# A change to a kernel

A Trainium2 kernel in Tile. Each change is traced through the code before it is run; then its result is given, and at the end why.

## The inputs

From the reference program:

~~~python
kernel_name = 'mk_metaformer_d4_conv_nhwc128_228c95'
~~~

The reference program's inputs, by name, type and shape:

~~~text
x: float32 [4, 64, 128, 128]
L0_conv_k_spec: float32 [1, 8, 16, 9, 2]
L0_conv_k_sw: float32 [1, 8]
L0_conv_k_sb: float32 [8]
L0_conv_q_spec: float32 [1, 8, 16, 9, 2]
L0_conv_q_sw: float32 [1, 8]
L0_conv_q_sb: float32 [8]
L0_conv_v_spec: float32 [1, 8, 16, 9, 2]
L0_conv_v_sw: float32 [1, 8]
L0_conv_v_sb: float32 [8]
L0_conv_p_spec: float32 [8, 1, 32, 17, 2]
L0_conv_p_sw: float32 [8, 1]
L0_conv_p_sb: float32 [1]
L0_conv_m1_spec: float32 [1, 1, 32, 17, 2]
L0_conv_m1_sw: float32 [1, 1]
L0_conv_m1_sb: float32 [1]
L0_conv_m2_spec: float32 [1, 1, 32, 17, 2]
L0_conv_m2_sw: float32 [1, 1]
L0_conv_m2_sb: float32 [1]
L0_conv_n1_g: float32 [1]
L0_conv_n1_b: float32 [1]
L0_conv_an_g: float32 [1]
L0_conv_an_b: float32 [1]
L0_conv_n2_g: float32 [1]
L0_conv_n2_b: float32 [1]
L0_conv_mo_g: float32 [1]
L0_conv_mo_b: float32 [1]
L0_ffn_W: float32 [128, 128]
L0_ffn_V: float32 [128, 128]
L0_ffn_gamma: float32 [128]
L0_ffn_beta: float32 [128]
L1_conv_enc_w: float32 [256, 128]
L1_conv_enc_b: float32 [256]
L1_conv_dec_w: float32 [128, 256]
L1_conv_dec_b: float32 [128]
L1_ffn_router_w: float32 [128, 8]
L1_ffn_router_b: float32 [8]
L1_ffn_expert_w: float32 [8, 128, 128]
L1_ffn_expert_b: float32 [8, 128]
L2_conv_ln_g: float32 [64]
L2_conv_ln_b: float32 [64]
L2_conv_in_proj_w: float32 [256, 64]
L2_conv_conv_w: float32 [128, 1, 4]
L2_conv_conv_b: float32 [128]
L2_conv_x_proj_w: float32 [36, 128]
L2_conv_dt_proj_w: float32 [128, 4]
L2_conv_dt_proj_b: float32 [128]
L2_conv_A_log: float32 [128, 16]
L2_conv_D: float32 [128]
L2_conv_out_proj_w: float32 [64, 128]
L2_conv_fc1_w: float32 [512, 128]
L2_conv_fc1_b: float32 [512]
L2_conv_fc2_w: float32 [128, 512]
L2_conv_fc2_b: float32 [128]
L2_ffn_W: float32 [128, 128]
L2_ffn_V: float32 [128, 128]
L2_ffn_gamma: float32 [128]
L2_ffn_beta: float32 [128]
L3_conv_gcn_weight: float32 [1024, 1024]
L3_conv_gcn_bias: float32 [1024]
L3_conv_gcn_q_w: float32 [256, 1024]
L3_conv_gcn_q_b: float32 [256]
L3_conv_gcn_k_w: float32 [256, 1024]
L3_conv_gcn_k_b: float32 [256]
L3_conv_gcn_v_w: float32 [1024, 1024]
L3_conv_gcn_v_b: float32 [1024]
L3_conv_q_w: float32 [256, 1024]
L3_conv_q_b: float32 [256]
L3_conv_k_w: float32 [256, 1024]
L3_conv_k_b: float32 [256]
L3_conv_v_w: float32 [1024, 1024]
L3_conv_v_b: float32 [1024]
L3_ffn_gate_w: float32 [64, 128]
L3_ffn_gate_b: float32 [64]
L3_ffn_weight1: float32 [64, 129, 512]
L3_ffn_weight2: float32 [64, 513, 128]
~~~

## The kernel

This version passes the check below. Parts that the changes do not touch are left out, as marked.

~~~python
import math
from contextlib import ExitStack
import numpy as np
import concourse.bass as bass
import concourse.tile as tile
from concourse import mybir
from concourse.masks import make_identity
F32 = mybir.dt.float32
I32 = mybir.dt.int32
# ... lines 10 to 15 stand in the diff
PSUM = bass.MemoryType.PSUM
DRAM = bass.MemoryType.DRAM
P = 128
B, H, W, C = 4, 64, 128, 128
NI = B * H
class Env:
    def __init__(self, ctx, tc):
        self.tc, self.nc = tc, tc.nc
        nc = self.nc
        pool = ctx.enter_context(tc.tile_pool(name="env", bufs=1))
        self.cells = pool
        self.scratch = ctx.enter_context(tc.tile_pool(name="scratch", bufs=4))
        self.ident = pool.tile([P, P], F32, name="ident")
        make_identity(nc, self.ident)
        self.mean_w = pool.tile([P, P], F32, name="mean_w")
        nc.vector.memset(self.mean_w, 1.0 / P)
        self.eps5 = pool.tile([P, 1], F32, name="eps5")
        nc.vector.memset(self.eps5, 1e-5)
        self.eps6 = pool.tile([P, 1], F32, name="eps6")
        nc.vector.memset(self.eps6, 1e-6)
def rsqrt(env, out, var, eps):
    nc = env.nc
    p, n = out.shape
    v = env.scratch.tile([P, 32], F32, name="rsqrt_v")[0:p, 0:n]
    t = env.scratch.tile([P, 32], F32, name="rsqrt_t")[0:p, 0:n]
    nc.vector.tensor_scalar(v, var, eps[0:p], None, ALU.add)
    nc.scalar.activation(out, v, AF.Sqrt)
    nc.vector.reciprocal(out, out)
# ... lines 44 to 47 left out
def row_stats(env, pool, x, n, tag):
    nc = env.nc
    st = pool.tile([P, n, 6], F32, name=tag + "_st")
    mv = pool.tile([P, n, 2], F32, name=tag + "_mv")
    for j in range(n):
        nc.vector.bn_stats(st[:, j, :], x[:, j, :])
        nc.vector.bn_aggr(mv[:, j, :], st[:, j, :])
    return mv
def layer_norm(env, pool, y, x, n, eps, tag):
    nc = env.nc
    mv = row_stats(env, pool, x, n, tag)
    rs = pool.tile([P, n], F32, name=tag + "_rs")
    rsqrt(env, rs, mv[:, :, 1], eps)
    for j in range(n):
        nc.vector.tensor_scalar(
            y[:, j, :], x[:, j, :], mv[:, j, 0:1], rs[:, j : j + 1], ALU.subtract, ALU.mult
        )
    return mv, rs
def image_stats(env, pool, psum, mv, n, tag):
    nc = env.nc
    mu = pool.tile([P, n], F32, name=tag + "_mu")
    var = pool.tile([P, n], F32, name=tag + "_var")
    d = pool.tile([P, n], F32, name=tag + "_d")
    ps = psum.tile([P, n], F32, name="stat")
    nc.tensor.matmul(ps, env.mean_w, mv[:, :, 0], start=True, stop=True)
    nc.vector.tensor_copy(mu, ps)
    nc.vector.tensor_sub(d, mv[:, :, 0], mu)
    nc.vector.tensor_mul(d, d, d)
    nc.vector.tensor_add(d, d, mv[:, :, 1])
    ps2 = psum.tile([P, n], F32, name="stat")
    nc.tensor.matmul(ps2, env.mean_w, d, start=True, stop=True)
    nc.vector.tensor_copy(var, ps2)
    return mu, var
def l0_constants():
# ... lines 82 to 85 left out
    th = 2 * np.pi * np.outer(n, kx) / 128
    fx = np.concatenate([np.cos(th), -np.sin(th)], 1) / 128
    k64 = np.arange(-32, 32)
    e = np.einsum("hk,wk->wh", np.exp(2j * np.pi * np.outer(np.arange(64), k64) / 64),
# ... lines 90 to 125 left out
def inverse_dft(nc, sb, psum, l1, l2, n, ex, ey, use):
    for t0 in range(0, n, 4):
        pz = psum.tile([34, 4, W], F32, name="pz")
# ... lines 129 to 133 left out
        pi = psum.tile([P, 4, C], F32, name="pi")
# ... lines 135 to 137 left out
def l0_conv(env, x, out, tscr, prm, cst):
    nc, tc = env.nc, env.tc
    KCH = ((0, 11), (11, 22), (22, 32))
    with ExitStack() as ctx:
        cp = ctx.enter_context(tc.tile_pool(name="l0cst", bufs=1))
# ... lines 143 to 166 left out
        low = [cp.tile([32, P, 34], F32, name="l1_%d" % g) for g in range(2)]
        mix = [cp.tile([P, P], F32, name="at2_%d" % g) for g in range(2)]
        with tc.tile_pool(name="l0modes", bufs=1) as mp:
# ... lines 170 to 181 left out
            with tc.tile_pool(name="l0w", bufs=1) as wp:
# ... lines 183 to 210 left out
                t0 = wp.tile([P, 1], F32, name="t0")
                nc.vector.tensor_copy(dc, sc["p_sb"])
                for h in range(8):
# ... lines 214 to 218 left out
                    pr, pi = p[:, :, :, 0], p[:, :, :, 1]
# ... lines 220 to 237 left out
            for g in range(2):
                i0 = g * P
                with ExitStack() as gctx:
# ... lines 241 to 245 left out
                    with tc.tile_pool(name="l0a", bufs=1) as ap, tc.tile_pool(name="l0b", bufs=2) as bp, tc.tile_pool(
# ... lines 247 to 252 left out
                            xt = bp.tile([P, NB, C], F32, name="xt")
# ... lines 254 to 271 left out
                                p1 = psum.tile([P, 192], F32, name="p1")
# ... lines 273 to 276 left out
                                p2 = psum.tile([64, 8, 64], F32, name="p2")
# ... lines 278 to 292 left out
                    with tc.tile_pool(name="l0a", bufs=1) as ap, tc.tile_pool(name="l0b", bufs=2) as bp, tc.tile_pool(
# ... lines 294 to 318 left out
                                pt = psum.tile([96, 3, P], F32, name="p1")
# ... lines 320 to 324 left out
                            psc = psum.tile([P, P], F32, name="p2")
# ... lines 326 to 350 left out
                            pt = psum.tile([P, P], F32, name="p1")
# ... lines 352 to 374 left out
                            pt = psum.tile([32, 4, P], F32, name="p1")
# ... lines 376 to 378 left out
                        pt = psum.tile([P, P], F32, name="p1")
# ... lines 380 to 382 left out
                        pt = psum.tile([P, P], F32, name="p1")
                        nc.tensor.transpose(pt, ah, env.ident)
                        nc.vector.scalar_tensor_tensor(at2, pt, acol, env.ident, ALU.mult, ALU.add)
        for g in range(2):
            i0 = g * P
            with tc.tile_pool(name="l0y", bufs=1) as yp:
                y = yp.tile([P, P, C], F32, name="y")
                with tc.tile_pool(name="l0t", bufs=1) as tp, tc.tile_pool(name="l0tp", bufs=3, space=PSUM) as psum:
# ... lines 391 to 394 left out
                        pm = psum.tile([P, 4, P], F32, name="pm")
# ... lines 396 to 400 left out
def l0_mixer(env, x, out, i0, y, l1, fx, fy, ex, ey, mw, sc):
    nc, tc = env.nc, env.tc
    NB = 16
    with tc.tile_pool(name="l0m", bufs=2) as sb, tc.tile_pool(name="l0s", bufs=2) as sm, tc.tile_pool(
# ... lines 405 to 409 left out
                p1 = psum.tile([P, 8, 64], F32, name="p1", bufs=1)
# ... lines 411 to 415 left out
                p2 = psum.tile([32, 8, 34], F32, name="p2", bufs=1)
# ... lines 417 to 449 left out
            xt = sb.tile([P, NB, C], F32, name="xt")
# ... lines 451 to 506 left out
def rnn_ffn(env, x, out, w, vt, gamma, beta):
    nc, tc = env.nc, env.tc
    T = H * W
    L, NCH = RNN_L, T // RNN_L
    with tc.tile_pool(name="rc", bufs=1) as cp, tc.tile_pool(name="rw", bufs=3) as sb:
        xn = cp.tile([P, B, T], F32, name="xn")
# ... lines 513 to 517 left out
        bt = cp.tile([P, 1], F32, name="bt")
# ... lines 519 to 521 left out
        st = cp.tile([P, NI // 4, 6], F32, name="st")
        bias = cp.tile([P, 1], F32, name="bias")
        start = cp.tile([P, B, NCH], F32, name="start")
        nc.vector.memset(start, 0.0)
        steps = xn.rearrange("p b (k l) -> p b k l", l=L)
        def inputs(psum, stats):
            for i in range(0, NI, 4):
                xt = sb.tile([P, 4, C], F32, name="xt")
                nc.sync.dma_start(xt, x[i : i + 4].rearrange("t w c -> w t c"))
                ln = sb.tile([P, 4, C], F32, name="ln")
# ... lines 532 to 542 left out
        def step(zp, t, prev, put):
            for b in range(0, B, 2):
                z = zp.tile([P, 2, NCH], F32, name="z")
                nc.tensor.matmul(z, wt, steps[:, b : b + 2, :, t], start=True, stop=prev is None)
                if prev is not None:
                    nc.tensor.matmul(z, vt_sb, prev(b), start=False, stop=True)
                put(z, b)
# ... lines 550 to 557 left out
        with tc.tile_pool(name="rp", bufs=2, space=PSUM) as psum:
# ... lines 559 to 562 left out
            mv = cp.tile([P, 2], F32, name="mv")
# ... lines 564 to 574 left out
        with tc.tile_pool(name="rz", bufs=4, space=PSUM) as zp:
# ... lines 576 to 578 left out
                def put(z, b):
                    if t < L - 1:
                        sigmoid(new[:, b : b + 2, :], z)
                    else:
                        sigmoid(start[:, b : b + 2, 1:NCH], z[:, :, 0 : NCH - 1])
# ... lines 584 to 605 left out
        xv = x.rearrange("(b h) w c -> h w b c", b=B)
        ov = out.rearrange("(b h) w c -> h w b c", b=B)
        with tc.tile_pool(name="rt", bufs=3, space=PSUM) as tp:
            for h in range(H):
                xt = sb.tile([P, B, C], F32, name="xt")
# ... lines 611 to 641 left out
def l1_sort(env, dscr, pk):
    nc, tc = env.nc, env.tc
    n = W * W
    with tc.tile_pool(name="sk", bufs=1) as kp, tc.tile_pool(name="st", bufs=3) as sb:
        for g in range(2):
            key = kp.tile([P, n], F32, name="key")
# ... lines 648 to 692 left out
NSORT = 8192
ROW0 = [n * (2 * W - 1 - n) // 2 for n in range(W)]
SEG, TIES = 256, 64
# ... lines 696 to 718 left out
def l1_ranks(env, dscr, pk, masks, tables):
# ... lines 720 to 723 left out
    with ExitStack() as ctx:
        kp = ctx.enter_context(tc.tile_pool(name="sk", bufs=1))
        mp = ctx.enter_context(tc.tile_pool(name="sm", bufs=3))
        sb = ctx.enter_context(tc.tile_pool(name="sb", bufs=2))
        psum = ctx.enter_context(tc.tile_pool(name="sp", bufs=1, space=PSUM))
# ... lines 729 to 742 left out
        first = kp.tile([P, 2], F32, name="first")
# ... lines 744 to 805 left out
            at = sb.tile([P, NSORT // SEG, 8], U32, name="at")
# ... lines 807 to 821 left out
            cp = sb.tile([P, NSORT // SEG, 8], I32, name="cp")
# ... lines 823 to 894 left out
        tiles = [[keys[0], keys[1]], [keys[2], keys[1]]]
# ... lines 896 to 908 left out
        pm = psum.tile([1, P], F32, name="pm")
# ... lines 910 to 921 left out
    yt = sb.tile([P, n, P], F32, name=tag + "T")
# ... lines 923 to 928 left out
def l1_distances(env, x, dscr):
    nc, tc = env.nc, env.tc
    with tc.tile_pool(name="dc", bufs=1) as cp, tc.tile_pool(name="ds", bufs=3) as sb, tc.tile_pool(
        name="dp", bufs=2, space=PSUM
    ) as psum:
# ... lines 934 to 936 left out
        for i in range(0, NI, 4):
            xt = sb.tile([P, 4, C], F32, name="xt")
            nc.sync.dma_start(xt, x[i : i + 4].rearrange("t w c -> w t c"))
            _, xT = normed_transposed(env, sb, psum, xt, 4, env.eps6, "xl")
# ... lines 941 to 947 left out
            pr = psum.tile([P, 4, P], F32, name="pr")
# ... lines 949 to 954 left out
def l1_layer(env, x, out, dscr, pk, masks, cv, ff, tables):
# ... lines 956 to 958 left out
    NB, E = 8, 8
    with tc.tile_pool(name="ec", bufs=1) as cp, tc.tile_pool(name="es", bufs=2) as sb, tc.tile_pool(
        name="ep", bufs=1, space=PSUM
    ) as psum, tc.tile_pool(name="ep2", bufs=2, space=PSUM) as ps2:
# ... lines 963 to 970 left out
        pm = psum.tile([P, C], F32, name="pl")
# ... lines 972 to 977 left out
        pm = psum.tile([P, C], F32, name="pl")
# ... lines 979 to 996 left out
        for i in range(0, NI, NB):
            xt = sb.tile([P, NB, C], F32, name="xt")
# ... lines 999 to 1001 left out
            half = rt.rearrange("p t m -> p (t m)").bitcast(I16).rearrange("p (t m s) -> p t m s", t=NB, s=2)
            above = sb.tile([P, NB, W], F32, name="above")
# ... lines 1004 to 1006 left out
            _, xT = normed_transposed(env, sb, ps2, xt, NB, env.eps6, "xl")
            nc.vector.tensor_add(xt, xt, cst.unsqueeze(1).to_broadcast([P, NB, C]))
            for j0 in range(0, NB, 4):
                pt = ps2.tile([P, 4, P], F32, name="pt")
                for j in range(4):
                    nc.tensor.matmul(pt[:, j, :], env.ident, below_t[:, j0 + j, :], start=True, stop=False)
                    nc.tensor.matmul(pt[:, j, :], above[:, j0 + j, :], env.ident, start=False, stop=True)
                wT = sb.tile([P, 4, P], F32, name="wT")
                nc.scalar.activation(wT, pt, AF.Ln, scale=1.0 / (W * W))
# ... lines 1016 to 1019 left out
                nc.vector.reciprocal(ws, pw)
# ... lines 1021 to 1024 left out
                nc.scalar.copy(v, pv)
                po = ps2.tile([P, 4, C], F32, name="pv")
                for j in range(4):
                    nc.tensor.matmul(po[:, j, :], wT[:, j, :], v[:, j, :], start=True, stop=True)
                for j in range(4):
                    xj = xt[:, j0 + j, :]
                    nc.vector.scalar_tensor_tensor(xj, po[:, j, :], ws[:, j : j + 1], xj, ALU.mult, ALU.add)
            _, xT = normed_transposed(env, sb, ps2, xt, NB, env.eps5, "xl")
# ... lines 1033 to 1036 left out
            nc.vector.tensor_add(e, pl, rb.unsqueeze(1).to_broadcast([P, NB, E]))
            mx = sb.tile([P, NB], F32, name="mx")
            nc.vector.tensor_reduce(mx, e, AX.X, ALU.max)
            nc.vector.tensor_sub(e, e, mx.unsqueeze(2).to_broadcast([P, NB, E]))
            nc.scalar.activation(e, e, AF.Exp)
            sm = sb.tile([P, NB], F32, name="sm")
            nc.vector.tensor_reduce(sm, e, AX.X, ALU.add)
            nc.vector.reciprocal(sm, sm)
            nc.vector.tensor_mul(e, e, sm.unsqueeze(2).to_broadcast([P, NB, E]))
            ei = e.unsqueeze(3).to_broadcast([P, NB, E, E])
            ej = e.unsqueeze(2).to_broadcast([P, NB, E, E])
# ... lines 1048 to 1051 left out
            nc.vector.tensor_mul(eq, eq, below.unsqueeze(1).to_broadcast([P, NB, E, E]))
# ... lines 1053 to 1056 left out
            nc.vector.scalar_tensor_tensor(g, rk, 1.5, e, ALU.is_lt, ALU.mult)
            nc.vector.tensor_reduce(sm, g, AX.X, ALU.add)
            nc.vector.reciprocal(sm, sm)
            nc.vector.tensor_mul(g, g, sm.unsqueeze(2).to_broadcast([P, NB, E]))
            for j0 in range(0, NB, 4):
                pg = psum.tile([E, 4, P], F32, name="pl")
                for j in range(4):
                    nc.tensor.transpose(pg[:, j, :], g[:, j0 + j, :], env.ident)
                gT = sb.tile([E, 4, P], F32, name="gT")
                nc.scalar.copy(gT, pg)
                pb = psum.tile([P, 4, C], F32, name="pb")
                for j in range(4):
                    nc.tensor.matmul(pb[:, j, :], gT[:, j, :], eb8, start=True, stop=True)
                nc.vector.tensor_add(xt[:, j0 : j0 + 4, :], xt[:, j0 : j0 + 4, :], pb)
                for j in range(j0, j0 + 4):
                    xj = xt[:, j, :]
                    for k in range(0, E, 4):
                        pe = ps2.tile([P, 4, C], F32, name="pv")
                        nc.tensor.matmul(pe, xT[:, j, :], ew[:, k : k + 4, :], start=True, stop=True)
                        for q in range(4):
                            nc.vector.scalar_tensor_tensor(
                                xj, pe[:, q, :], g[:, j, k + q : k + q + 1], xj, ALU.mult, ALU.add
                            )
            nc.gpsimd.dma_start(out[i : i + NB].rearrange("t w c -> w t c"), xt)
# ... lines 1081 to 1093 stand in the diff
            nc.sync.dma_start(t, src)
            return t
        half = cp.tile([P, P], F32, name="half")
        nc.vector.memset(half, 0.0)
        for b in range(2):
            nc.vector.memset(half[b * H : b * H + H, b * H : b * H + H], 1.0 / H)
        win = cp.tile([P, 2 * D], F32, name="win")
        lg = cp.tile([P, 1], F32, name="lg")
        lb = cp.tile([P, 1], F32, name="lb")
        for b in range(2):
            s = slice(b * H, b * H + H)
# ... lines 1105 to 1121 stand in the diff
        nc.scalar.activation(am, am, AF.Exp)
        nc.vector.tensor_scalar(am, am, -1.0, None, ALU.mult)
        dd = load("dd", [P, 1], prm["D"].unsqueeze(1))
        wo = load("wo", [P, H], prm["out_proj_wT"])
        f1 = load("f1", [P, F, P], prm["fc1_wT"].rearrange("c (k f) -> c k f", k=F))
# ... lines 1127 to 1248 stand in the diff
    nc.vector.tensor_reduce(m, e, AX.X, ALU.max)
    nc.vector.tensor_scalar(e, e, m, None, ALU.subtract)
    nc.scalar.activation(e, e, AF.Exp)
    nc.vector.tensor_reduce(m, e, AX.X, ALU.add)
    nc.vector.reciprocal(m, m)
    nc.vector.tensor_scalar(e, e, m, None, ALU.mult)
def l3_conv(env, x, out, prm):
    nc, tc = env.nc, env.tc
    PIX, G, KT, O = 1024, 32, 8, 2
    TOP = 2 * G // 3
    with ExitStack() as ctx:
        cp = ctx.enter_context(tc.tile_pool(name="gc", bufs=1))
        xl = [cp.tile([P, W, C], F32, name="xl%d" % g) for g in range(2)]
        gb = [cp.tile([P, P], F32, name="gb%d" % g) for g in range(2)]
        with ExitStack() as mctx:
            mp = mctx.enter_context(tc.tile_pool(name="gm", bufs=1))
            sb = mctx.enter_context(tc.tile_pool(name="gs", bufs=2))
            psum = mctx.enter_context(tc.tile_pool(name="gp", bufs=2, space=PSUM))
            poolT = mp.tile([P, KT, 2 * P], F32, name="poolT")
            for g in range(2):
                pooled = mp.tile([P, PIX], F32, name="pooled")
                for w0 in range(0, W, 4):
                    xw = xl[g][:, w0 : w0 + 4, :]
                    nc.sync.dma_start(xw, x[g * P : g * P + P, w0 : w0 + 4, :])
                    layer_norm(env, sb, xw, xw, 4, env.eps6, "ln")
                    nc.vector.tensor_reduce(
                        pooled[:, w0 * 8 : w0 * 8 + 32], xw.rearrange("p a (q b) -> p q a b", b=4), AX.XY, ALU.add
                    )
                nc.vector.tensor_scalar(pooled, pooled, 1.0 / 16, None, ALU.mult)
                for k in range(0, KT, 4):
                    pt = psum.tile([P, 4, P], F32, name="pa")
                    for j in range(4):
                        nc.tensor.transpose(pt[:, j, :], pooled[:, (k + j) * P : (k + j + 1) * P], env.ident)
                    nc.scalar.copy(poolT[:, k : k + 4, g * P : g * P + P], pt)
            preT = mp.tile([P, KT, P], F32, name="preT")
# ... lines 1284 to 1286 left out
            def column(name, n):
                t = mp.tile([P, n], F32, name=name)
                nc.sync.dma_start(t, prm[name].rearrange("(k p) -> p k", p=P))
                return t
            def weights(name, o0):
                wt = sb.tile([P, KT, O * P], F32, name="w256")
                nc.sync.dma_start(wt, prm[name].rearrange("(k p) o -> p k o", p=P)[:, :, o0 : o0 + O * P])
                return wt
            def project(name, src, n):
                wt = weights(name + "_wT", 0)
                bias = column(name + "_b", O)
                dst = mp.tile([P, O, n], F32, name=name)
                for o in range(O):
                    ps = psum.tile([P, n], F32, name="pa")
                    for k in range(KT):
                        nc.tensor.matmul(
                            ps, wt[:, k, o * P : o * P + P], src[:, k, :], start=(k == 0), stop=(k == KT - 1)
                        )
                    nc.scalar.activation(dst[:, o, :], ps, AF.Identity, bias=bias[:, o : o + 1])
                return dst
            row = mp.tile([P, PIX], F32, name="row")
            q = project("gcn_q", preT, P)
            k_ = project("gcn_k", preT, P)
            pa = psum.tile([P, P], F32, name="pa")
            for o in range(O):
                nc.tensor.matmul(pa, k_[:, o, :], q[:, o, :], start=(o == 0), stop=(o == O - 1))
            adj = mp.tile([P, G], F32, name="adj")
            for b in range(B):
                s = slice(b * G, b * G + G)
                nc.vector.tensor_copy(adj[s], pa[s, s])
            softmax_rows(env, mp, adj, G, "adj_m")
            below = mp.tile([P, PIX], F32, name="pooled").rearrange("p (i j) -> p i j", i=G)
# ... lines 1319 to 1321 left out
            ai = adj.unsqueeze(2).to_broadcast([P, G, G])
# ... lines 1323 to 1344 left out
            pa = psum.tile([P, P], F32, name="pa")
# ... lines 1346 to 1348 left out
            bias = column("gcn_v_b", KT)
            vT = mp.tile([P, KT, P], F32, name="vT")
            for p in range(KT):
                if p % O == 0:
                    wt = weights("gcn_v_wT", p * P)
                ps = psum.tile([P, P], F32, name="pa")
# ... lines 1355 to 1359 left out
            def wide(src, wname):
                for h in range(0, PIX, O * P):
                    wt = weights(wname, h)
                    ps = psum.tile([P, O * P], F32, name="pw")
# ... lines 1364 to 1369 left out
            bias = column("gcn_bias", KT)
            posT = mp.tile([P, KT, P], F32, name="vT")
            for k in range(KT):
                ps = psum.tile([P, P], F32, name="pa")
# ... lines 1374 to 1376 left out
            key = project("k", poolT, 2 * P)
# ... lines 1378 to 1383 left out
            for g in range(2):
                pa = psum.tile([P, P], F32, name="pa")
# ... lines 1386 to 1398 left out
                pa = psum.tile([P, P], F32, name="pa")
# ... lines 1400 to 1402 left out
                for h in range(2):
                    ps = psum.tile([P, 512], F32, name="pw")
# ... lines 1405 to 1410 left out
                pa = psum.tile([P, P], F32, name="pa")
# ... lines 1412 to 1415 left out
        with tc.tile_pool(name="go", bufs=3) as sb, tc.tile_pool(name="gop", bufs=4, space=PSUM) as psum:
            for g in range(2):
                for w0 in range(0, W, 8):
                    xt = sb.tile([P, 8, C], F32, name="xt")
                    nc.sync.dma_start(xt, x[g * P : g * P + P, w0 : w0 + 8, :])
                    for w in range(0, 8, 4):
                        ps = psum.tile([P, 4, C], F32, name="ps")
# ... lines 1423 to 1425 left out
def l3_ffn(env, x, out, prm):
    nc, tc = env.nc, env.tc
    E, K, T, KH = 64, 8, H * W, 4
    rows = x.rearrange("t w c -> (t w) c")
    with ExitStack() as ctx:
        cp = ctx.enter_context(tc.tile_pool(name="xc", bufs=1))
        sb = ctx.enter_context(tc.tile_pool(name="xs", bufs=2))
# ... lines 1433 to 1438 left out
        b1 = cp.tile([P, E, KH], F32, name="b1")
        b2 = cp.tile([P, C], F32, name="b2")
        for b in range(2):
            nc.sync.dma_start(b2[b * E : b * E + E], prm["weight2"][:, KH * P, :])
        with tc.tile_pool(name="xp", bufs=2, space=PSUM) as psum, tc.tile_pool(name="xq", bufs=1) as qp:
# ... lines 1444 to 1446 left out
                pt = psum.tile([P, E], F32, name="ps")
                nc.tensor.transpose(pt, b1r[:, k, :], env.ident[0:E, 0:E])
                nc.vector.tensor_copy(b1[:, :, k], pt)
            for g in range(2):
                lg = prob[g]
                for b in range(2):
                    for h in range(0, H, 4):
                        i = (2 * g + b) * H + h
                        xt = sb.tile([P, 4, C], F32, name="xt")
                        nc.sync.dma_start(xt, x[i : i + 4].rearrange("t w c -> w t c"))
                        _, xT = normed_transposed(env, sb, psum, xt, 4, env.eps5, "xl")
                        ps = psum.tile([E, 4 * P], F32, name="ps")
# ... lines 1459 to 1473 left out
                rest = qp.tile([P, T], F32, name="rest")
                nc.vector.match_replace(rest, top, lg, -1.0)
                nc.vector.scalar_tensor_tensor(lg, rest, 0.0, lg, ALU.is_lt, ALU.mult)
                at = sb.tile([P, K], I32, name="at")
# ... lines 1478 to 1481 left out
                xg = sb.tile([P, K, C], F32, name="xg")
# ... lines 1483 to 1492 left out
                pt = psum.tile([P, P], F32, name="ps")
# ... lines 1494 to 1496 left out
        NE = 4
        with tc.tile_pool(name="xw", bufs=3) as wp, tc.tile_pool(name="xwp", bufs=2, space=PSUM) as psum:
            for e0 in range(0, E, NE):
                w1 = wp.tile([P, NE, KH * P], F32, name="w1")
# ... lines 1501 to 1517 left out
                po = psum.tile([P, NE, B], F32, name="po")
# ... lines 1519 to 1524 left out
        with tc.tile_pool(name="xo", bufs=3) as op, tc.tile_pool(name="xop", bufs=3, space=PSUM) as psum:
# ... lines 1526 to 1537 left out
                            ps = psum.tile([P, 4, C], F32, name="ps")
# ... lines 1539 to 1545 left out
def metaformer(tc, a, out, cst):
    with ExitStack() as ctx:
        env = Env(ctx, tc)
        nc = tc.nc
        dp = ctx.enter_context(tc.tile_pool(name="dram", bufs=1, space=DRAM))
        state = [dp.tile([NI, W, C], F32, name="state%d" % i) for i in range(6)]
# ... lines 1552 to 1563 left out
        f0, f2 = part("L0_ffn_"), part("L2_ffn_")
# ... lines 1565 to 1596 left out
~~~

## The check

Each version is built for the chip and then run in the instruction-level simulator with its race detector on. The run must end, and the outputs must be finite and agree with the reference within bounds. A version can fail by a data race, a semaphore race, a deadlock, NaN or inf, wrong values, a read of memory that it has not written, or a refusal by the build. The simulator fills memory that was never written with NaN and refuses most reads of bytes that still belong to an earlier tile. Tile gives a tile its slot at its first write; tiles of one tag take their slots in the order in which the code first writes them, while other ready work may be reordered; a deadlock over slots is found when the kernel is built.

## Change 1, to the kernel above

~~~diff
--- before.py
+++ after.py
@@ -10,6 +10,7 @@
 U32 = mybir.dt.uint32
 I16 = mybir.dt.int16
 U8 = mybir.dt.uint8
+BF16 = mybir.dt.bfloat16
 AF = mybir.ActivationFunctionType
 ALU = mybir.AluOpType
 AX = mybir.AxisListType
@@ -1081,13 +1082,16 @@
 def l2_conv(env, x, out, prm):
     nc, tc = env.nc, env.tc
     D, S, R, F = 128, 16, 4, 4
-    NW = 4
+    NW, N = 4, 2 * S
     L = NW * C
+    HG = 4
+    LAG = 4
+    T = 2 * S
     with ExitStack() as ctx:
         cp = ctx.enter_context(tc.tile_pool(name="mc", bufs=1))
         sb = ctx.enter_context(tc.tile_pool(name="ms", bufs=2))
-        psum = ctx.enter_context(tc.tile_pool(name="mp", bufs=2, space=PSUM))
-        pbc = ctx.enter_context(tc.tile_pool(name="mb", bufs=3, space=PSUM))
+        pa = ctx.enter_context(tc.tile_pool(name="mp", bufs=2, space=PSUM))
+        pB = ctx.enter_context(tc.tile_pool(name="mb", bufs=2, space=PSUM))
         p1 = ctx.enter_context(tc.tile_pool(name="m1", bufs=1, space=PSUM))
         def load(name, shape, src):
             t = cp.tile(shape, F32, name=name)
@@ -1105,17 +1109,35 @@
             nc.sync.dma_start(win[s], prm["in_proj_wT"])
             nc.sync.dma_start(lg[s], prm["ln_g"].unsqueeze(1))
             nc.sync.dma_start(lb[s], prm["ln_b"].unsqueeze(1))
-        pb = psum.tile([P, 2], F32, name="pa")
+        pb = pa.tile([P, 2], F32, name="pa")
         for k in range(2):
             nc.tensor.matmul(pb[:, k : k + 1], win[0:H, k * D : k * D + D], lb[0:H], start=True, stop=True)
         bin_ = cp.tile([P, 2], F32, name="bin")
         nc.vector.tensor_copy(bin_, pb)
-        nc.vector.tensor_scalar(win, win, lg, None, ALU.mult)
+        nc.vector.tensor_scalar(win, win, lg, -1.0, ALU.mult, ALU.mult)
         cw = load("cw", [P, 4], prm["conv_w"].rearrange("d o k -> d (o k)"))
         cb = load("cb", [P, 1], prm["conv_b"].unsqueeze(1))
-        xp = load("xp", [P, R + 2 * S], prm["x_proj_wT"])
-        xr = cp.tile([P, 2 * S, P], F32, name="xr")
-        nc.vector.tensor_copy(xr, xp[:, R:].unsqueeze(2).to_broadcast([P, 2 * S, P]))
+        cwb = cp.tile([P, 4, P], F32, name="cwb")
+        nc.vector.tensor_copy(cwb, cw.unsqueeze(2).to_broadcast([P, 4, P]))
+        wconv = cp.tile([P, 4, D], F32, name="wconv")
+        for k in range(4):
+            pc = pa.tile([P, D], F32, name="pa")
+            nc.tensor.matmul(pc, cwb[:, k, :], env.ident, start=True, stop=True)
+            nc.vector.tensor_mul(wconv[:, k, :], win[:, 0:D], pc)
+        csum = cp.tile([P, 4], F32, name="csum")
+        nc.vector.tensor_copy(csum[:, 0:1], cw[:, 0:1])
+        for k in range(1, 4):
+            nc.vector.tensor_add(csum[:, k : k + 1], csum[:, k - 1 : k], cw[:, k : k + 1])
+        nc.vector.tensor_scalar(csum, csum, bin_[:, 0:1], None, ALU.mult)
+        nc.vector.tensor_add(cb, cb, csum[:, 3:4])
+        xp = cp.tile([P, 3 * N + R], F32, name="xp")
+        for k in range(3):
+            nc.sync.dma_start(xp[:, k * N : k * N + N], prm["x_proj_wT"][:, R:])
+        nc.sync.dma_start(xp[:, 3 * N :], prm["x_proj_wT"][:, 0:R])
+        pick = cp.tile([3 * N, N, P], BF16, name="pick")
+        for k in range(3):
+            q = slice(k * N, k * N + N)
+            nc.vector.tensor_copy(pick[q], env.ident[q, q].unsqueeze(2).to_broadcast([N, N, P]))
         dtw = load("dtw", [R, D], prm["dt_proj_wT"])
         dtb = load("dtb", [P, 1], prm["dt_proj_b"].unsqueeze(1))
         am = load("am", [P, S], prm["A_log"])
@@ -1127,122 +1149,294 @@
         b1 = load("b1", [P, F], prm["fc1_b"].rearrange("(k f) -> f k", k=F))
         f2 = load("f2", [P, F, C], prm["fc2_wT"].rearrange("(k f) c -> f k c", k=F))
         b2 = load("b2", [P, C], prm["fc2_b"].partition_broadcast(P))
+        minus1 = cp.tile([P, 1], F32, name="minus1")
+        nc.vector.memset(minus1, -1.0)
         state = [cp.tile([P, S], F32, name="state%d" % b) for b in range(2)]
-        for g in range(2):
+        chunks = [(g, w0) for g in range(2) for w0 in range(0, W, NW)]
+        boxes = [{} for _ in chunks]
+        turns = {}
+        def at(turn, *steps):
+            turns.setdefault(turn, []).extend(steps)
+        def base_table():
+            nc.scalar.preload_act_table_set("natural_log_exp_and_others")
+        def tile_of(box, key, shape, name=None, bufs=2, dt=F32, pool=None):
+            box[key] = (pool or sb).tile(shape, dt, name=name or key, bufs=bufs)
+            return box[key]
+        def norm(n, t0):
+            g, w0 = chunks[n]
+            x_ = boxes[n]
             xg = x[g * P : g * P + P]
-            last = [None, None]
-            for w0 in range(0, W, NW):
-                xt = sb.tile([P, NW, C], F32, name="xt")
-                nc.sync.dma_start(xt, xg[:, w0 : w0 + NW, :])
-                xc = sb.tile([P, NW, C], F32, name="xc")
-                layer_norm(env, sb, xc, xt, NW, env.eps6, "ln")
-                xn = xc.rearrange("p w c -> p (w c)")
-                pm = psum.tile([P, L], F32, name="pa")
-                nc.tensor.matmul(pm, half, xn, start=True, stop=True)
-                nc.vector.tensor_sub(xn, xn, pm)
-                sq = sb.tile([P, L], F32, name="sq")
-                nc.scalar.activation(sq, xn, AF.Square)
-                pm = psum.tile([P, L], F32, name="pa")
-                nc.tensor.matmul(pm, half, sq, start=True, stop=True)
-                v = sb.tile([P, L], F32, name="v")
-                nc.vector.tensor_scalar(v, pm, env.eps5, None, ALU.add)
-                nc.scalar.activation(sq, v, AF.Sqrt)
-                nc.vector.reciprocal(sq, sq)
-                t = sb.tile([P, L], F32, name="t")
-                nc.vector.tensor_mul(t, sq, sq)
-                nc.vector.tensor_mul(t, t, v)
-                nc.vector.tensor_scalar(t, t, -0.5, 1.5, ALU.mult, ALU.add)
-                nc.vector.tensor_mul(xn, xn, sq)
-                nc.vector.tensor_mul(xn, xn, t)
+            def start():
+                nc.sync.dma_start(tile_of(x_, "xt", [P, NW, C]), xg[:, w0 : w0 + NW, :])
+                tile_of(x_, "st", [P, NW, 6])
+                tile_of(x_, "mv", [P, NW, 2])
+            def stats(js):
+                for j in js:
+                    nc.vector.bn_stats(x_["st"][:, j, :], x_["xt"][:, j, :])
+                    nc.vector.bn_aggr(x_["mv"][:, j, :], x_["st"][:, j, :])
+            def var():
+                nc.vector.tensor_scalar(tile_of(x_, "v4", [P, NW]), x_["mv"][:, :, 1], env.eps6, None, ALU.add)
+            def root():
+                rs = tile_of(x_, "rs4", [P, NW])
+                nc.scalar.activation(rs, x_["v4"], AF.Ln)
+                nc.scalar.activation(rs, rs, AF.Exp, scale=-0.5)
+            def scale(js):
+                rs = x_["rs4"]
+                if 0 in js:
+                    t4, v4 = tile_of(x_, "t4", [P, NW]), x_["v4"]
+                    nc.vector.scalar_tensor_tensor(t4, rs, -0.5, rs, ALU.mult, ALU.mult)
+                    nc.vector.tensor_mul(t4, t4, v4)
+                    nc.vector.scalar_tensor_tensor(rs, t4, 1.5, rs, ALU.add, ALU.mult)
+                    tile_of(x_, "xn", [P, 3 + L], bufs=3)
+                for j in js:
+                    nc.vector.tensor_scalar(
+                        x_["xn"][:, 3 + j * C : 3 + j * C + C], x_["xt"][:, j, :], x_["mv"][:, j, 0:1],
+                        rs[:, j : j + 1], ALU.subtract, ALU.mult,
+                    )
+            def mean():
+                nc.tensor.matmul(tile_of(x_, "pm", [P, L], "pn", 1, pool=p1), half, x_["xn"][:, 3:], start=True, stop=True)
+            def centre():
+                nc.vector.tensor_sub(x_["xn"][:, 3:], x_["xn"][:, 3:], x_["pm"])
+            def square():
+                nc.scalar.activation(tile_of(x_, "sq", [P, L], bufs=1), x_["xn"][:, 3:], AF.Square)
+            def mean2():
+                nc.tensor.matmul(tile_of(x_, "pm", [P, L], "pn", 1, pool=p1), half, x_["sq"], start=True, stop=True)
+            def log():
+                nc.scalar.activation(tile_of(x_, "v", [P, L], bufs=1), x_["pm"], AF.Identity, bias=env.eps5)
+                nc.scalar.activation(tile_of(x_, "rs", [P, L], bufs=1), x_["v"], AF.Ln)
+            def exp():
+                nc.scalar.activation(x_["rs"], x_["rs"], AF.Exp, scale=-0.5)
+                nc.scalar.activation(tile_of(x_, "r2", [P, L], bufs=1), x_["rs"], AF.Square, scale=math.sqrt(0.5))
+            def newton1():
+                nc.gpsimd.tensor_tensor(x_["r2"], x_["r2"], x_["v"], ALU.mult)
+            def newton2():
+                nc.vector.scalar_tensor_tensor(x_["rs"], x_["r2"], -1.5, x_["rs"], ALU.add, ALU.mult)
+            def done():
+                xn = x_["xn"]
+                if w0 == 0:
+                    nc.gpsimd.memset(xn[:, 0:3], 0.0)
+                else:
+                    nc.gpsimd.tensor_copy(xn[:, 0:3], boxes[n - 1]["xn"][:, L : L + 3])
+                nc.gpsimd.tensor_tensor(xn[:, 3:], xn[:, 3:], x_["rs"], ALU.mult)
+            at(t0, start)
+            at(t0 + 14, lambda: stats((0, 1)))
+            at(t0 + 15, lambda: stats((2, 3)), var)
+            at(t0 + 17, root)
+            at(t0 + 18, lambda: scale((0, 1)))
+            at(t0 + 19, lambda: scale((2, 3)))
+            at(t0 + 20, mean)
+            at(t0 + 21, centre)
+            at(t0 + 22, square)
+            at(t0 + 23, mean2)
+            at(t0 + 24, log)
+            at(t0 + 25, exp)
+            at(t0 + 26, newton1)
+            at(t0 + 28, newton2)
+            at(t0 + 29, done)
+        def project(n, t0):
+            g, w0 = chunks[n]
+            x_ = boxes[n]
+            def load_res():
+                xg = x[g * P : g * P + P]
+                for b in range(2):
+                    res = tile_of(x_, "res%d" % b, [P, NW // 2, C], bufs=3)
+                    xv = xg[b * H : b * H + H].rearrange("h (q s) c -> s h q c", s=2)
+                    for s in range(2):
+                        nc.sync.dma_start(res[s * H : s * H + H], xv[s, :, w0 // 2 : w0 // 2 + NW // 2, :])
+            def conv(b):
+                hs = slice(b * H, b * H + H)
+                pc = tile_of(x_, "pc%d" % b, [P, L], "pa", pool=pa)
+                for k in range(4):
+                    nc.tensor.matmul(pc, wconv[hs, k, :], x_["xn"][hs, k : k + L], start=(k == 0), stop=(k == 3))
+                if w0 == 0:
+                    for t in range(3):
+                        nc.vector.tensor_sub(pc[:, t : t + 1], pc[:, t : t + 1], csum[:, 2 - t : 3 - t])
+            def silu():
+                for b in range(2):
+                    nc.scalar.activation(tile_of(x_, "xs%d" % b, [P, L], bufs=3), x_["pc%d" % b], AF.Silu, bias=cb)
                 for b in range(2):
                     hs = slice(b * H, b * H + H)
-                    xv = xg[hs].rearrange("h (q s) c -> s h q c", s=2)
-                    ov = out[g * P + b * H : g * P + b * H + H].rearrange("h (q s) c -> s h q c", s=2)
-                    qs = slice(w0 // 2, w0 // 2 + NW // 2)
-                    res = sb.tile([P, NW // 2, C], F32, name="res")
-                    for s in range(2):
-                        nc.sync.dma_start(res[s * H : s * H + H], xv[s, :, qs, :])
-                    xi = sb.tile([P, 3 + L], F32, name="xi%d" % b)
-                    if w0 == 0:
-                        nc.vector.memset(xi[:, 0:3], 0.0)
-                    else:
-                        nc.vector.tensor_copy(xi[:, 0:3], last[b][:, L : L + 3])
-                    last[b] = xi
-                    pi = psum.tile([P, L], F32, name="pa")
-                    nc.tensor.matmul(pi, win[hs, 0:D], xn[hs], start=True, stop=True)
-                    nc.scalar.activation(xi[:, 3:], pi, AF.Identity, bias=bin_[:, 0:1])
-                    pz = psum.tile([P, L], F32, name="pa")
-                    nc.tensor.matmul(pz, win[hs, D:], xn[hs], start=True, stop=True)
-                    z = sb.tile([P, L], F32, name="z")
-                    nc.scalar.activation(z, pz, AF.Silu, bias=bin_[:, 1:2])
-                    xs = sb.tile([P, L], F32, name="xs")
-                    nc.vector.tensor_scalar(xs, xi[:, 0:L], cw[:, 0:1], None, ALU.mult)
-                    for k in range(1, 4):
-                        nc.vector.scalar_tensor_tensor(xs, xi[:, k : k + L], cw[:, k : k + 1], xs, ALU.mult, ALU.add)
-                    nc.scalar.activation(xs, xs, AF.Silu, bias=cb)
-                    pr = psum.tile([R, L], F32, name="pa")
-                    nc.tensor.matmul(pr, xp[:, 0:R], xs, start=True, stop=True)
-                    r = sb.tile([R, L], F32, name="r")
-                    nc.scalar.copy(r, pr)
-                    pu = psum.tile([P, L], F32, name="pa")
-                    nc.tensor.matmul(pu, dtw, r, start=True, stop=True)
-                    u = sb.tile([P, L], F32, name="u")
-                    nc.scalar.activation(u, pu, AF.Identity, bias=dtb)
-                    e = sb.tile([P, L], F32, name="e")
-                    nc.scalar.activation(e, u, AF.Abs)
-                    nc.scalar.activation(e, e, AF.Exp, scale=-1.0)
-                    w = sb.tile([P, L], F32, name="w")
-                    nc.vector.tensor_scalar(w, e, 1.0, None, ALU.add)
-                    lw = sb.tile([P, L], F32, name="lw")
-                    nc.scalar.activation(lw, w, AF.Ln)
-                    nc.vector.tensor_scalar(w, w, -1.0, 1e-30, ALU.add, ALU.add)
-                    nc.vector.reciprocal(w, w)
-                    nc.vector.scalar_tensor_tensor(lw, lw, 1e-30, w, ALU.add, ALU.mult)
-                    nc.vector.tensor_mul(lw, lw, e)
-                    dt = sb.tile([P, L], F32, name="dt")
-                    nc.vector.scalar_tensor_tensor(dt, u, 0.0, lw, ALU.max, ALU.add)
-                    dx = sb.tile([P, L], F32, name="dx")
-                    nc.vector.tensor_mul(dx, dt, xs)
-                    hist = sb.tile([P, S, L], F32, name="hist")
-                    py = p1.tile([P, L], F32, name="py")
-                    for s in range(S):
-                        da = sb.tile([P, L], F32, name="da", bufs=3)
-                        nc.scalar.activation(da, dt, AF.Exp, scale=am[:, s : s + 1])
-                        pB = pbc.tile([P, L], F32, name="pbc")
-                        nc.tensor.matmul(pB, xr[:, s, :], xs, start=True, stop=True)
-                        db = sb.tile([P, L], F32, name="db", bufs=3)
-                        nc.vector.tensor_mul(db, dx, pB)
-                        first = 0.0 if w0 == 0 else state[b][:, s : s + 1]
-                        nc.vector.tensor_tensor_scan(hist[:, s, :], da, db, first, ALU.mult, ALU.add)
-                        pC = pbc.tile([P, L], F32, name="pbc")
-                        nc.tensor.matmul(pC, xr[:, S + s, :], xs, start=True, stop=True)
-                        nc.vector.tensor_mul(db, hist[:, s, :], pC)
-                        nc.tensor.matmul(py, env.ident, db, start=(s == 0), stop=(s == S - 1))
-                    nc.vector.tensor_copy(state[b], hist[:, :, L - 1])
-                    y = sb.tile([P, L], F32, name="y")
-                    nc.vector.scalar_tensor_tensor(y, xs, dd, py, ALU.mult, ALU.add)
-                    nc.vector.tensor_mul(y, y, z)
-                    po = psum.tile([P, NW, H], F32, name="pa")
-                    for j in range(NW):
-                        nc.tensor.matmul(po[:, j, :], y[:, j * C : j * C + C], wo, start=True, stop=True)
-                    o = sb.tile([P, NW * H], F32, name="o")
-                    nc.scalar.copy(o, po.rearrange("c w h -> c (w h)"))
-                    pf = p1.tile([P, F, NW * H], F32, name="pf")
+                    pz = tile_of(x_, "pz%d" % b, [P, L], "pa", pool=pa)
+                    nc.tensor.matmul(pz, win[hs, D:], x_["xn"][hs, 3:], start=True, stop=True)
+                for b in range(2):
+                    nc.scalar.activation(
+                        tile_of(x_, "z%d" % b, [P, L], bufs=3), x_["pz%d" % b], AF.Silu, bias=bin_[:, 1:2]
+                    )
+                base_table()
+            def bcr(b):
+                ps = tile_of(x_, "ps%d" % b, [3 * N + R, L], "pa", pool=pa)
+                nc.tensor.matmul(ps, xp, x_["xs%d" % b], start=True, stop=True)
+                nc.scalar.copy(tile_of(x_, "bt%d" % b, [3 * N, L], dt=BF16), ps[0 : 3 * N])
+                nc.scalar.copy(tile_of(x_, "r%d" % b, [R, L], bufs=1), ps[3 * N :])
+            def rest(b):
+                nc.vector.tensor_sub(
+                    tile_of(x_, "rest%d" % b, [2 * N, L], bufs=1), x_["ps%d" % b][0 : 2 * N], x_["bt%d" % b][0 : 2 * N]
+                )
+            def middle(b):
+                nc.scalar.copy(x_["bt%d" % b][0 : 2 * N], x_["rest%d" % b])
+            def low(b):
+                bt = x_["bt%d" % b]
+                nc.gpsimd.tensor_tensor(bt[0:N], x_["rest%d" % b][0:N], bt[0:N], ALU.subtract)
+            def steps(b):
+                pu = tile_of(x_, "pu%d" % b, [P, L], "pa", pool=pa)
+                nc.tensor.matmul(pu, dtw, x_["r%d" % b], start=True, stop=True)
+            def parts(b):
+                pu = x_["pu%d" % b]
+                nc.scalar.activation(tile_of(x_, "e%d" % b, [P, L], bufs=1), pu, AF.Abs, bias=dtb)
+                nc.scalar.activation(tile_of(x_, "up%d" % b, [P, L], bufs=1), pu, AF.Relu, bias=dtb)
+            def exp(b):
+                nc.scalar.activation(x_["e%d" % b], x_["e%d" % b], AF.Exp, scale=-1.0)
+            def one_more(b):
+                w = tile_of(x_, "w%d" % b, [P, L], bufs=1)
+                nc.scalar.activation(w, x_["e%d" % b], AF.Identity, bias=1.0)
+                nc.scalar.activation(tile_of(x_, "less%d" % b, [P, L], "less", 1), w, AF.Identity, bias=minus1)
+            def log(b):
+                nc.scalar.activation(x_["w%d" % b], x_["w%d" % b], AF.Ln)
+            def lost(b):
+                nc.gpsimd.tensor_tensor(x_["e%d" % b], x_["e%d" % b], x_["less%d" % b], ALU.subtract)
+            def add_lost(b):
+                nc.gpsimd.tensor_tensor(x_["up%d" % b], x_["up%d" % b], x_["e%d" % b], ALU.add)
+            def size(b):
+                nc.gpsimd.tensor_tensor(
+                    tile_of(x_, "dt%d" % b, [P, L]), x_["w%d" % b], x_["up%d" % b], ALU.add
+                )
+            def scaled(b):
+                nc.gpsimd.tensor_tensor(
+                    tile_of(x_, "dx%d" % b, [P, L]), x_["dt%d" % b], x_["xs%d" % b], ALU.mult
+                )
+            at(t0, lambda: conv(0))
+            at(t0 + 1, lambda: conv(1))
+            at(t0 + 2, silu)
+            at(t0 + 4, lambda: bcr(0))
+            at(t0 + 5, lambda: bcr(1), lambda: rest(0))
+            at(t0 + 6, lambda: middle(0), lambda: rest(1))
+            at(t0 + 7, lambda: middle(1))
+            at(t0 + 9, lambda: low(0))
+            at(t0 + 10, lambda: low(1))
+            at(t0 + 11, lambda: steps(0))
+            at(t0 + 12, lambda: parts(0), lambda: steps(1))
+            at(t0 + 13, lambda: exp(0), lambda: parts(1))
+            at(t0 + 14, lambda: one_more(0), lambda: exp(1))
+            at(t0 + 15, lambda: lost(0))
+            at(t0 + 16, lambda: one_more(1), lambda: log(0))
+            at(t0 + 17, lambda: lost(1), lambda: log(1))
+            at(t0 + 18, lambda: add_lost(0))
+            at(t0 + 19, lambda: size(0))
+            at(t0 + 20, lambda: add_lost(1), load_res)
+            at(t0 + 21, lambda: size(1))
+            at(t0 + 22, lambda: scaled(0))
+            at(t0 + 24, lambda: scaled(1))
+        def leave(n, t0):
+            g, w0 = chunks[n]
+            x_ = boxes[n]
+            def sums(b):
+                y = tile_of(x_, "y%d" % b, [P, L], bufs=1)
+                nc.vector.scalar_tensor_tensor(y, x_["xs%d" % b], dd, x_["py%d" % b], ALU.mult, ALU.add)
+            def gate(b):
+                nc.gpsimd.tensor_tensor(x_["y%d" % b], x_["y%d" % b], x_["z%d" % b], ALU.mult)
+            def project_out(b):
+                po = p1.tile([P, NW, H], F32, name="pn")
+                for j in range(NW):
+                    nc.tensor.matmul(po[:, j, :], x_["y%d" % b][:, j * C : j * C + C], wo, start=True, stop=True)
+                nc.scalar.copy(tile_of(x_, "o%d" % b, [P, NW * H], bufs=1), po.rearrange("c w h -> c (w h)"))
+            def bias(b):
+                res = x_["res%d" % b]
+                nc.gpsimd.tensor_tensor(res, res, b2.unsqueeze(1).to_broadcast([P, NW // 2, C]), ALU.add)
+            def layer1(b):
+                for k0 in range(0, F, 2):
+                    pf = tile_of(x_, "pf%d%d" % (b, k0), [P, 2, NW * H], "pa", pool=pa)
+                    for k in range(2):
+                        nc.tensor.matmul(pf[:, k, :], f1[:, k0 + k, :], x_["o%d" % b], start=True, stop=True)
+            def gelu(b):
+                gl = tile_of(x_, "gl%d" % b, [P, F, NW * H], bufs=1)
+                for k in range(F):
+                    nc.scalar.activation(
+                        gl[:, k, :], x_["pf%d%d" % (b, k // 2 * 2)][:, k % 2, :], AF.Gelu, bias=b1[:, k : k + 1]
+                    )
+            def layer2(b):
+                p2 = tile_of(x_, "p2%d" % b, [P, NW // 2, C], "pn", 1, pool=p1)
+                for q in range(NW // 2):
                     for k in range(F):
-                        nc.tensor.matmul(pf[:, k, :], f1[:, k, :], o, start=True, stop=True)
-                    gl = sb.tile([P, F, NW * H], F32, name="gl")
-                    for k in range(F):
-                        nc.scalar.activation(gl[:, k, :], pf[:, k, :], AF.Gelu, bias=b1[:, k : k + 1])
-                    p2 = psum.tile([P, NW // 2, C], F32, name="pa")
-                    for q in range(NW // 2):
-                        for k in range(F):
-                            nc.tensor.matmul(
-                                p2[:, q, :], gl[:, k, q * P : q * P + P], f2[:, k, :], start=(k == 0), stop=(k == F - 1)
-                            )
-                    nc.vector.tensor_add(res, res, b2.unsqueeze(1).to_broadcast([P, NW // 2, C]))
-                    nc.vector.tensor_add(res, res, p2)
-                    for s in range(2):
-                        nc.gpsimd.dma_start(ov[s, :, qs, :], res[s * H : s * H + H])
+                        nc.tensor.matmul(
+                            p2[:, q, :], x_["gl%d" % b][:, k, q * P : q * P + P], f2[:, k, :],
+                            start=(k == 0), stop=(k == F - 1),
+                        )
+            def put(b):
+                res = x_["res%d" % b]
+                nc.vector.tensor_add(res, res, x_["p2%d" % b])
+                ov = out[g * P + b * H : g * P + b * H + H].rearrange("h (q s) c -> s h q c", s=2)
+                for s in range(2):
+                    nc.sync.dma_start(ov[s, :, w0 // 2 : w0 // 2 + NW // 2, :], res[s * H : s * H + H])
+            at(t0 - S + LAG, lambda: sums(0))
+            at(t0 - S + LAG + 3, lambda: gate(0))
+            at(t0 + LAG, lambda: sums(1))
+            at(t0 + LAG + 1, lambda: gate(1))
+            at(t0 + 6, lambda: project_out(0))
+            at(t0 + 7, lambda: project_out(1), lambda: bias(0))
+            at(t0 + 8, lambda: layer1(0), lambda: bias(1))
+            at(t0 + 9, lambda: gelu(0), lambda: layer1(1), lambda: gelu(1), base_table)
+            at(t0 + 11, lambda: layer2(0))
+            at(t0 + 12, lambda: put(0), lambda: layer2(1))
+            at(t0 + 13, lambda: put(1))
+        def unit(t):
+            n, b, s = t // T, t % T // S, t % S
+            return boxes[n], b, s, chunks[n][1] == 0
+        units = len(chunks) * T
+        live = {}
+        def decay(t):
+            x_, b, s, _ = unit(t)
+            da = sb.tile([P, L], F32, name="da", bufs=5)
+            nc.scalar.activation(da, x_["dt%d" % b], AF.Exp, scale=am[:, s : s + 1])
+            live["da", t] = da
+        def spread(t):
+            x_, b, s, _ = unit(t)
+            bs = pB.tile([P, L], F32, name="bs")
+            nc.tensor.matmul(bs, pick[:, s, :], x_["bt%d" % b], start=True, stop=True)
+            cs = p1.tile([P, L], F32, name="cs")
+            nc.tensor.matmul(cs, pick[:, S + s, :], x_["bt%d" % b], start=True, stop=True)
+            cc = sb.tile([P, L], F32, name="cc", bufs=4)
+            nc.scalar.copy(cc, cs)
+            live["bs", t], live["cc", t] = bs, cc
+        def one_state(t):
+            x_, b, s, first = unit(t)
+            db = p1.tile([P, L], F32, name="db")
+            nc.vector.tensor_mul(db, x_["dx%d" % b], live.pop(("bs", t)))
+            if s % HG == 0:
+                live["hist"] = sb.tile([P, HG, L], F32, name="hist", bufs=3)
+            hist = live["hist"]
+            h = hist[:, s % HG, :]
+            nc.vector.tensor_tensor_scan(
+                h, live.pop(("da", t)), db, 0.0 if first else state[b][:, s : s + 1], ALU.mult, ALU.add
+            )
+            gs = sb.tile([P, L], F32, name="gs", bufs=6)
+            nc.gpsimd.tensor_tensor(gs, h, live.pop(("cc", t)), ALU.mult)
+            if s % HG == HG - 1:
+                nc.gpsimd.tensor_copy(state[b][:, s - HG + 1 : s + 1], hist[:, :, L - 1])
+            live["gs", t] = gs
+        def summed(t):
+            x_, b, s, _ = unit(t)
+            if s == 0:
+                tile_of(x_, "py%d" % b, [P, L], "py", 1, pool=p1)
+            nc.tensor.matmul(x_["py%d" % b], env.ident, live.pop(("gs", t)), start=(s == 0), stop=(s == S - 1))
+        nc.scalar.activation(minus1, minus1, AF.Copy)
+        E_ = mybir.EngineType
+        with tc.manual_schedule(engines={E_.PE, E_.Activation, E_.DVE, E_.Pool}):
+            base_table()
+            for n in range(len(chunks)):
+                norm(n, T * (n - 2))
+                project(n, T * (n - 1))
+                leave(n, T * (n + 1))
+            for t in range(-2 * T, units + T):
+                if 0 <= t + 3 < units:
+                    decay(t + 3)
+                if 0 <= t + 1 < units:
+                    spread(t + 1)
+                if 0 <= t < units:
+                    one_state(t)
+                for step in turns.pop(t, ()):
+                    step()
+                if 0 <= t - LAG < units:
+                    summed(t - LAG)
 def softmax_rows(env, sb, e, n, name):
     nc = env.nc
     m = sb.tile([P, 1], F32, name=name)
~~~

### Trace

1. Hunks in order.
   - Header: adds the `BF16` alias.
   - `l2_conv` head: adds `N`=32, `HG`=4, `LAG`=4, `T`=32. PSUM pools become `pa` (2 bufs), `pB` (2) and `p1` (1).
   - Weights: `win` gains a factor -1. New `cwb`, `wconv`, `csum`, a 100-column `xp`, and bf16 `pick` [96,32,128]. `cb` is changed in place.
   - `minus1` is new. The straight loop becomes turns: `norm`, `project`, `leave`, `decay`, `spread`, `one_state` and `summed`, under `tc.manual_schedule` for PE, ACT, DVE and Pool. Output DMAs move from gpsimd to sync.

2. PSUM banks. `pa` has one tag with 2 slots, `bs` has 2, and `pn`, `cs`, `db`, `py` have 1 each. The largest tile is [P,512] fp32 = 2 KiB, one bank. The total is 2+2+4 = 8 banks, exactly the budget.

3. SBUF, in bytes per partition.
   - `xt` 4096, `xn` 6180, the four norm temporaries 8192, `res` 6144, `xs`+`z` 24576, `bt` 4096, `r`+`rest` 8192.
   - `e`/`up`/`w` 12288, `less` 2048, `dt`+`dx` 16384, `y` 4096, `o` 2048, `gl` 8192.
   - `da` 10240, `cc` 8192, `hist` 24576, `gs` 12288. These come to about 162 KB.
   - Constants add about 20 KB (`pick` 8192, `cwb`, `wconv`, `f1` and `f2` 2048 each). About 182 KB against 208 KiB leaves ample room.

4. Sign of the scaling. `newton2` computes `(r2 - 1.5)*rs` with r2 = 0.5·rs²·v, so `rs` comes out negated. `win` is multiplied by -1 after `pb` has read the plain `win`, so `bin_` keeps its sign and -1·-1 restores the product. `scale` uses t4 = -0.5·rs²·v4 and `(t4+1.5)*rs`, which is positive. These agree.

5. Folded convolution. `pc[m,d] = cw[d,k]` from `cwb` against the identity, and `wconv` = `win[:,0:D]`·pc. The input bias through the taps is csum[3]·bin, added to `cb`. At w0 == 0, column 0 sees only tap 3, so csum[2] must be removed; column 1 removes csum[1], column 2 csum[0]. The code subtracts `csum[:, 2 - t : 3 - t]`, which matches. The first three columns of `xn` are zeroed or copied from the previous chunk's `[L:L+3]`, already final one period earlier.

6. bf16 split. All 96 rows of `bt` get bf16(ps). `rest` = ps − bt on rows 0–63. `middle` writes bf16(rest) there, and `low` writes rest − middle on rows 0–31. Rows 0–31, 32–63 and 64–95 then hold low, middle and high. `pick` has an identity block at each, so K=96 sums the three into fp32 PSUM, about 24 bits. `rest(b)` runs before `middle(b)`, so it sees the high part. `ps[3 * N :]` starts at partition 96, a quadrant start.

7. Softplus. w = fl(1+e), less = w−1, e −= less, and the result is ln w + relu(u) + (e−less). `less` reads `w` at turns 14/16, and `log` overwrites it at 16/17, later on the same engine and tracked. The shared one-slot `less`: less0 is written at 14, read at 15, and less1 is written at 16. The arithmetic holds, and 1+e > 0 keeps Ln finite.

8. Does any one-slot or two-slot PSUM tag wait on a later instruction? With turns modulo 32:
   - `pa`: pc0, pc1 at 0, 1; read at 2, then pz0, pz1 in the same step; ps0 at 4, ps1 at 5, freed by `rest` at 5, 6; layer1(0) fills two slots at 8. At 9 the order is gelu(0), layer1(1), gelu(1); pu0 at 11; at 12 parts(0) then pu1. At most two are live.
   - `pn`: project_out at 6 and 7, each evacuated in its own step; layer2(0) at 11; put(0) precedes layer2(1) at 12; mean 20, centre 21, mean2 23, log 24. One live at a time.
   - `py`: b=0 ends in `summed` at turn 19, `sums(0)` is at 20, and py1's first write is in `summed` at 20, after the steps. b=1 ends at 32+3, `sums(1)` is at 32+4, and the next py0 follows in that turn.
   - `cs` is copied out at once; `db` is consumed by the following scan; two `bs` cover the one-turn lead.

9. SBUF slots. `da` has 4 live of 5. `gs` lives from t to t+4, so 5 of 6. `cc` has 2 of 4. `xs`/`z` of chunk n are written at T(n−1)+2 and last used at T(n+1)+4 and +5; with 3 slots the reuse is at T(n+2)+2. `res` is loaded at T(n−1)+20, stored at T(n+1)+13, and reused from T(n+2)+20. `bt`, `dt` and `dx` with 2 slots are reused only in the period after their last unit. Every slot wait points backwards in emitted order.

10. Boundaries. The first turn is −64, where norm(0) starts. Decay of unit 0 runs at turn −3 and dt0 is ready at −32+19 = −13. bt0 is finished at −32+9 and spread at −1; dx0 is ready at −32+22 and needed at 0. In a middle period, b=1's decay starts at Tn+13 against dt1 at T(n−1)+21. The last `put(1)` is at units+13, inside `units + T`. Nothing is left in `turns`.

11. State. At w0 == 0 the scan starts from 0.0, so `state` is never read unwritten. In later chunks column s is read by the scan before Pool overwrites its group of four at s%4 == 3. These are tracked tile accesses with waits.

12. Operand legality. `db` = dx·bs has one PSUM input, as do the scan (db), `centre`, `rest`, `sums` and `put`. The Trainium skill's PSUM page allows VectorE at most one PSUM tensor input, so this is met. VectorE writes to PSUM (`db`, the `pc` fix) are fp32. Each Pool operation (`newton1`, `done`, `low`, `lost`, `add_lost`, `size`, `scaled`, `gate`, `gs`, the `state` copy, `bias`) uses SBUF only. Two-input instructions start on the same partition on both sides.

13. Accumulation groups. conv keeps one group of four in its bank. `py` has its own bank across 16 units. `p2`, `pf` and `po` finish each column group before the next `start`; the PSUM page says `first_mm` clears bits and not data, so finished columns survive. The K=64 row halves write different tiles. `ps` is read by ACT and DVE in one bank, and tile dependencies serialise them.

14. Open points. `preload_act_table_set` and `manual_schedule` are builder calls whose bodies are not printed, and `bias=1.0` as a float constant is accepted or not by the builder. The separate `minus1` tile is consistent with 1.0 being available. The printed lines show no fault there.

15. Weighing. No line forms a forward wait, an unwritten read or a wrong product. The riskiest new access is the single `py` bank shared by both halves. It is closed by `for step in turns.pop(t, ())` running `sums` before `summed(t - LAG)` in the same turn. The forecast is that the version passes, with builder acceptance as the remaining doubt.

Verdict before the run: it passes the check (chance of passing: 79 in 100).

### Result

The version passed the check. It also gave the right result on a Trainium2 chip.

## Why change 1 passed

A near version deadlocked:

~~~text
DeadlockException: Deadlock detected!
Tile xt_59306 (needed by I-59307, InstDMACopy from kernel.py::1170) is waiting for a slot of tag 'xt' (without tag= or offset=, a tile's tag is its name) of pool 'ms' (bufs=2); all of that tag's slots are held by xt_58554, xt_58712.
Tile res0_60423 (needed by I-60424, InstDMACopy from kernel.py::1245) is waiting for a slot of tag 'res0' (without tag= or offset=, a tile's tag is its name) of pool 'ms' (bufs=3); all of that tag's slots are held by res0_58651, res0_59095, res0_59759.
[cut]
~~~

From that version to this one:

~~~diff
--- before.py
+++ after.py
@@ -1290,9 +1290,9 @@
                 w = tile_of(x_, "w%d" % b, [P, L], bufs=1)
                 nc.scalar.activation(w, x_["e%d" % b], AF.Identity, bias=1.0)
-                nc.scalar.activation(tile_of(x_, "w1%d" % b, [P, L], "w1", 1), w, AF.Identity, bias=minus1)
+                nc.scalar.activation(tile_of(x_, "less%d" % b, [P, L], "less", 1), w, AF.Identity, bias=minus1)
             def log(b):
                 nc.scalar.activation(x_["w%d" % b], x_["w%d" % b], AF.Ln)
             def lost(b):
-                nc.gpsimd.tensor_tensor(x_["e%d" % b], x_["e%d" % b], x_["w1%d" % b], ALU.subtract)
+                nc.gpsimd.tensor_tensor(x_["e%d" % b], x_["e%d" % b], x_["less%d" % b], ALU.subtract)
             def add_lost(b):
                 nc.gpsimd.tensor_tensor(x_["up%d" % b], x_["up%d" % b], x_["e%d" % b], ALU.add)
~~~

Tile gives tiles of one pool and tag the same slots, and the near version's message says a tile's tag is its name unless one is given. `tile_of` names a tile `name or key`. In `one_more(1)` the key `"w%d" % b` makes tag `w1`, with `bufs=1`.

The near version gave the w−1 tile the explicit name `"w1"`, also with 1 buffer, in the same pool `sb`. So at offset 16 `w` takes the only `w1` slot, and the next ACT instruction needs that slot while reading `w`. `w` is released only after `size(1)`, at offset 21, which needs `lost(1)`, which needs that tile. This is a cycle by the data and the slot alone, in whatever order other work is issued.

The passing line `tile_of(x_, "less%d" % b, [P, L], "less", 1)` gives the tile its own tag. Then less0 is written at 14 and read at 15, and less1 is written at 16 and read at 17.

The printed message names only `xt` (2 slots) and `res0` (3 slots), loads waiting for tiles that later work must release. They are likely downstream of the stalled ACT order; the printed part of the message does not name `w1`. The three renamed references are the whole difference, so the tag is pinned by the diff. The deadlock is found while building, so nothing reached a chip.

The trace in hindsight. Steps 7, 8 and 9 decided it: they order the one-slot tags, and the turns recount correctly (`less` 14, 15, 16; `py` 19, then 20). Step 7 treats `less` as a slot of its own, which is true, but no step compares explicit names with the generated keys `w0` and `w1`, the place where the near version broke. Step 15 chose `py` as the riskiest access instead. The space sum in step 3 recounts to 161,828 bytes for the listed tiles, and the eight banks in step 2 hold. The result settles step 14: `preload_act_table_set`, `manual_schedule` and `bias=1.0` are accepted by the builder.

To carry over. When tiles in one Tile pool take their tags from formatted keys, expand every key for each index and compare it with the explicit names: with one buffer, two tiles that must live together under one tag deadlock.
